# A change to a kernel

A Trainium2 kernel in Tile for eight cores. Each change is traced through the code before it is run; then its result is given, and at the end why.

## The inputs

From the reference program:

~~~python
kernel_name = 'mk_macaron_d1_jaxref_r8_e05bc9'
~~~

The reference program's inputs, by name, type and shape, before any split over the cores:

~~~text
L0_attn_x: bfloat16 [2, 1024, 128]
L0_attn_Wq: bfloat16 [128, 1024]
L0_attn_Wk: bfloat16 [128, 1024]
L0_attn_Wv: bfloat16 [128, 1024]
L0_attn_W_pre_th: bfloat16 [16, 16]
L0_attn_W_post_th: bfloat16 [16, 16]
L0_attn_mem_k: bfloat16 [16, 4, 64]
L0_attn_mem_v: bfloat16 [16, 4, 64]
L0_attn_head_scale_params: bfloat16 [1, 16, 1, 1]
L0_attn_Wg: bfloat16 [128, 1024]
L0_attn_bg: bfloat16 [1024]
L0_attn_Wo: bfloat16 [1024, 128]
L0_ffn_w_gate: bfloat16 [352, 128]
L0_ffn_w_up: bfloat16 [352, 128]
L0_ffn_w_down: bfloat16 [128, 352]
~~~

## The kernel

This version passes the check below. Parts that the changes do not touch are left out, as marked.

~~~python
from statistics import NormalDist
import concourse.bass as bass
import concourse.tile as tile
from concourse import mybir
F32 = mybir.dt.float32
BF = mybir.dt.bfloat16
FP = mybir.dt.float16
I32 = mybir.dt.int32
ALU = mybir.AluOpType
ACT = mybir.ActivationFunctionType
AX = mybir.AxisListType
PSUM = bass.MemoryType.PSUM
KIT = 5
NEG = -30000.0
MAGIC = 1.5 * 2.0 ** 22
RG = 16
ALL = [list(range(8))]
ORDER = [0, 1, 4, 5, 6, 7, 2, 3]
ACTIVE = 3
AGE = 0.15
TARGET = 59.5
def input_shard_spec() -> dict[str, tuple]:
    every = ("core_a", "core_b", "hbm")
    return {"L0_ffn_w_gate": (every, None), "L0_ffn_w_up": (every, None), "L0_ffn_w_down": (every, None)}
def width(rg):
    return 68 + 64 * rg
INF = 1e9
class Clock:
    bufs = {"big": 3, "small": 2}
    def __init__(self):
        self.free = {e: 0.0 for e in "TVAGS"}
        self.ready = {}
        self.rel = {r: [0.0] * n for r, n in self.bufs.items()}
        self.n = {r: 0 for r in self.bufs}
    def alloc(self, ring):
        i = self.n[ring] % self.bufs[ring]
        self.n[ring] += 1
        at, self.rel[ring][i] = self.rel[ring][i], INF
        return (ring, i, at)
    def release(self, h, at):
        self.rel[h[0]][h[1]] = at
    def start(self, eng, reads, rings):
        t = max([self.free[eng]] + [self.ready.get(r, INF if r[0] == "!" else 0.0) for r in reads])
        n = dict(self.n)
        for r in rings:
            t = max(t, self.rel[r][n[r] % self.bufs[r]])
            n[r] += 1
        return t
    def run(self, eng, cost, reads=(), write=None, at=0.0):
        t = max(self.start(eng, reads, ()), at if at < INF else 0.0) + cost
        self.free[eng] = t
        if write is not None:
            self.ready[write] = t + 0.13
        return t + 0.1
class K:
    def __init__(self, tc, ins, out):
        self.tc, self.nc, self.ins, self.out = tc, tc.nc, ins, out
        self.clk = Clock()
    def ptile(self, ring, shape, dtype, name):
        return (self.big if ring == "big" else self.small).tile(shape, dtype, tag=ring, name=name), self.clk.alloc(ring)
    def evac(self, dst, src, w, reads, write, accum=None, at=0.0):
        nc, clk = self.nc, self.clk
        ca, cv = 0.19 + w * 0.000833 + (0.09 if accum is not None else 0), 0.07 + w * 0.00104 + (0.06 if accum is not None else 0)
        if max(clk.free["A"], 0) + ca <= clk.free["V"] + cv:
            if accum is None:
                nc.scalar.copy(dst, src)
            else:
                nc.scalar.activation(dst, src, ACT.Identity, accum_out=accum)
            return clk.run("A", ca, reads, write, at)
        if accum is None:
            nc.vector.tensor_copy(out=dst, in_=src)
        else:
            nc.vector.tensor_scalar(out=dst, in0=src, scalar1=1.0, scalar2=0.0, op0=ALU.mult, op1=ALU.add, accum_out=accum)
        return clk.run("V", cv, reads, write, at)
    def quant(self, pool, x, P, T, out, tag):
        nc, V = self.nc, self.nc.vector
        nb = T // 16
        xb = x.rearrange("p (b k) -> p b k", k=16)
        s = pool.tile([P, nb], F32, name="qs" + tag)
        rs = pool.tile([P, nb], F32, name="qr" + tag)
        v = pool.tile([P, T], F32, name="qv" + tag)
        a = pool.tile([P, T], F32, name="qa" + tag)
        V.tensor_reduce(out=s[:], in_=xb, axis=AX.X, op=ALU.max, apply_absolute_value=True)
        V.tensor_scalar(out=s[:], in0=s[:], scalar1=1.0 / 6.0, scalar2=1e-12, op0=ALU.mult, op1=ALU.max)
        V.reciprocal(out=rs[:], in_=s[:])
        V.scalar_tensor_tensor(out=v[:].rearrange("p (b k) -> p b k", k=16), in0=xb, scalar=1.0 - 2.0 ** -22,
                               in1=rs[:].unsqueeze(2).broadcast_to([P, nb, 16]), op0=ALU.mult, op1=ALU.mult)
        V.tensor_scalar(out=a[:].bitcast(I32), in0=v[:].bitcast(I32), scalar1=0x7F800000, scalar2=None,
                        op0=ALU.bitwise_and)
        V.tensor_scalar(out=a[:], in0=a[:], scalar1=1.0, scalar2=MAGIC, op0=ALU.max, op1=ALU.mult)
        V.tensor_tensor(out=v[:], in0=v[:], in1=a[:], op=ALU.add)
        V.tensor_tensor(out=v[:], in0=v[:], in1=a[:], op=ALU.subtract)
        V.tensor_tensor(out=out.rearrange("p (b k) -> p b k", k=16), in0=v[:].rearrange("p (b k) -> p b k", k=16),
                        in1=s[:].unsqueeze(2).broadcast_to([P, nb, 16]), op=ALU.mult)
    def rsqrt(self, pool, x, P, n, tag):
        V = self.nc.vector
        y = pool.tile([P, n], F32, name="ry" + tag)
        u = pool.tile([P, n], F32, name="ru" + tag)
        V.tensor_scalar(out=y[:].bitcast(I32), in0=x.bitcast(I32), scalar1=-0.5, scalar2=1597463007.0, op0=ALU.mult, op1=ALU.add)
        for _ in range(3):
            V.scalar_tensor_tensor(out=u[:], in0=x, scalar=-0.5, in1=y[:], op0=ALU.mult, op1=ALU.mult)
            V.tensor_tensor(out=u[:], in0=u[:], in1=y[:], op=ALU.mult)
            V.scalar_tensor_tensor(out=y[:], in0=u[:], scalar=1.5, in1=y[:], op0=ALU.add, op1=ALU.mult)
        return y
    def layernorm(self, pool, x, n, out, tag, act):
        nc, V = self.nc, self.nc.vector
        st = pool.tile([128, n, 6], F32, name="st" + tag)
        mv = pool.tile([128, n, 2], F32, name="mv" + tag)
        ve = pool.tile([128, n], F32, name="ve" + tag)
# ... lines 110 to 113 left out
        V.tensor_scalar(out=ve[:], in0=mv[:, :, 1], scalar1=1e-5, scalar2=None, op0=ALU.add)
        if act:
            r = pool.tile([128, n], F32, name="rr" + tag)
# ... lines 117 to 123 left out
    def ffn(self, pool, x, tag, dst, act):
        nc, V, clk = self.nc, self.nc.vector, self.clk
        k = "ffn" + tag
        ln = pool.tile([128, 1, 128], F32, name="ln" + tag)
        self.layernorm(pool, x, 1, ln, tag, act)
        clk.run("V", 2.2, (k,), k)
        yield "V", (k,), ()
        xq = pool.tile([128, 128], F32, name="xq" + tag)
        self.quant(pool, ln[:, 0, :], 128, 128, xq[:], "x" + tag)
        clk.run("V", 2.7, (k,), k)
        yield "T", (k,), ("small",)
        tp, hd = self.ptile("small", [128, 128], F32, "tpx")
        nc.tensor.transpose(tp[:], xq[:], self.idf[:])
        clk.run("T", 0.3, (k,), k)
        xT = pool.tile([128, 128], F32, name="xT" + tag)
        nc.scalar.copy(xT[:], tp[:])
        clk.release(hd, clk.run("A", 0.3, (k,), k))
        yield "T", (k,), ("big",)
        wg, wu = self.fw[:, :, 0:44], self.fw[:, :, 44:88]
        gu, hd = self.ptile("big", [128, 1024], F32, "gu")
        nc.tensor.matmul(gu[:, 0:352], lhsT=xT[:], rhs=wg, start=True, stop=True)
        nc.tensor.matmul(gu[:, 512:864], lhsT=xT[:], rhs=wu, start=True, stop=True)
        clk.run("T", 1.5, (k,), k)
        h = pool.tile([128, 352], F32, name="h" + tag)
        hq = pool.tile([128, 352], F32, name="hq" + tag)
        th = pool.tile([128, 352], F32, name="th" + tag)
        nc.scalar.activation(th[:], gu[:, 0:352], ACT.Tanh, scale=0.5)
        clk.run("A", 0.5, (k,), k)
        yield "V", (k,), ()
        V.scalar_tensor_tensor(out=th[:], in0=th[:], scalar=1.0, in1=gu[:, 0:352], op0=ALU.add, op1=ALU.mult)
        V.scalar_tensor_tensor(out=h[:], in0=th[:], scalar=0.5, in1=gu[:, 512:864], op0=ALU.mult, op1=ALU.mult)
        clk.release(hd, clk.run("V", 1.0, (k,), k))
        self.quant(pool, h[:], 128, 352, hq[:], "h" + tag)
        clk.run("V", 4.0, (k,), k)
        yield "T", (k,), ("small",)
        hp, hd = self.ptile("small", [128, 4, 128], F32, "tph")
        for c in range(4):
            nc.tensor.transpose(hp[0:88, c, :], hq[:, 88 * c:88 * (c + 1)], self.idf[:])
        clk.run("T", 1.0, (k,), k)
        hT = pool.tile([128, 4, 128], F32, name="hT" + tag)
        nc.scalar.copy(hT[0:88], hp[0:88])
        clk.release(hd, clk.run("A", 0.6, (k,), k))
        yield "T", (k,), ("small",)
        dn, hd = self.ptile("small", [128, 128], F32, "dn")
        for c in range(4):
            o = 88 + 32 * (c % 2) + 16 * (c // 2)
            nc.tensor.matmul(dn[:], lhsT=hT[0:88, c, :], rhs=self.fw[0:88, :, o:o + 16], start=(c == 0), stop=(c == 3))
        clk.run("T", 1.0, (k,), k)
        dst(dn)
        clk.release(hd, clk.run("V", 0.3, (k,), k))
    def build(self):
        tc, nc = self.tc, self.nc
        with tc.tile_pool(name="const", bufs=1) as const, \
                tc.tile_pool(name="big", bufs=3, space=PSUM) as self.big, \
                tc.tile_pool(name="small", bufs=2, space=PSUM) as self.small:
            self.const = const
            with tc.tile_pool(name="fr", bufs=1) as self.fr:
                self.loads()
                self.front()
            with tc.tile_pool(name="work", bufs=1, reuse_waits="tile") as self.work:
                self.attention()
    def loads(self):
        tc, nc, ins, const, fr = self.tc, self.nc, self.ins, self.const, self.fr
        V, G = nc.vector, nc.gpsimd
        pid = nc.sync.partition_id()
        xs = ins["L0_attn_x"].rearrange("b (t p c) d -> c b p t d", c=4, p=128)
        self.xi = const.tile([128, 2, 128], BF, name="xi")
        nc.sync.dma_start(out=self.xi[:], in_=xs[bass.ds(pid % 4, 1), bass.ds(pid // 4, 1)].rearrange("o q p t d -> p (o q t) d"))
        self.wraw = fr.tile([128, 304], BF, name="wraw")
        G.memset(self.wraw[:], 0.0)
        nc.scalar.dma_start(out=self.wraw[0:44, 0:128], in_=ins["L0_ffn_w_gate"][:, :])
        nc.scalar.dma_start(out=self.wraw[44:88, 0:128], in_=ins["L0_ffn_w_up"][:, :])
        for h in range(2):
            nc.scalar.dma_start(out=self.wraw[16 * h:16 * h + 16, 128:304], in_=ins["L0_ffn_w_down"][:, 176 * h:176 * h + 176])
        self.W = {}
        for k in ("Wk", "Wq", "Wv", "Wg"):
            self.W[k] = const.tile([128, 1024], BF, name=k)
            nc.sync.dma_start(out=self.W[k][:], in_=ins["L0_attn_" + k][:, :])
        self.wpre = const.tile([16, 16], BF, name="wpre")
        nc.scalar.dma_start(out=self.wpre[:], in_=ins["L0_attn_W_pre_th"][:, :])
        self.wpost = const.tile([16, 16], BF, name="wpost")
        nc.scalar.dma_start(out=self.wpost[:], in_=ins["L0_attn_W_post_th"][:, :])
        self.mk = const.tile([32, 2, 64], BF, name="mk")
# ... lines 207 to 209 left out
        self.mvs = const.tile([4, 16, 64], BF, name="mvs")
        nc.sync.dma_start(out=self.mvs[:], in_=ins["L0_attn_mem_v"].rearrange("h n d -> n h d"))
        self.hs = const.tile([16, 1], BF, name="hs")
        nc.scalar.dma_start(out=self.hs[:], in_=ins["L0_attn_head_scale_params"].rearrange("o h a b -> h (o a b)"))
        self.bg8 = const.tile([8, 128], BF, name="bg8")
        nc.scalar.dma_start(out=self.bg8[:], in_=ins["L0_attn_bg"].rearrange("(c p) -> c p", p=128))
        self.Wo = const.tile([128, 8, 128], BF, name="Wo")
        nc.sync.dma_start(out=self.Wo[:], in_=ins["L0_attn_Wo"].rearrange("(c p) n -> p c n", p=128))
        idf = self.idf = const.tile([128, 128], F32, name="idf")
        G.memset(idf[:], 1.0)
        G.affine_select(out=idf[:], in_=idf[:], compare_op=ALU.is_equal, fill=0.0, base=0, pattern=[[-1, 128]], channel_multiplier=1)
        self.ident = const.tile([128, 128], FP, name="ident")
        G.tensor_copy(out=self.ident[:], in_=idf[:])
        self.identb = const.tile([128, 128], BF, name="identb")
        G.tensor_copy(out=self.identb[:], in_=idf[:])
        self.blk = const.tile([128, 8, 16], BF, name="blk")
        G.memset(self.blk[:], 0.0)
        for g in range(2):
            for ch in range(8):
                G.memset(self.blk[64 * g:64 * g + 64, ch, 2 * ch + g:2 * ch + g + 1], 1.0)
        self.selk = const.tile([64, 16, 64], BF, name="selk")
        G.memset(self.selk[:], 0.0)
        G.tensor_copy(out=self.selk[0:16], in_=idf[0:16, 0:16].unsqueeze(2).broadcast_to([16, 16, 64]))
        G.tensor_copy(out=self.selk[32:48], in_=idf[32:48, 32:48].unsqueeze(2).broadcast_to([16, 16, 64]))
        self.QB = const.tile([128, 8, RG, 2, 16], FP, name="QB")
        G.memset(self.QB[:], 0.0)
        self.hl = [[const.tile([64, 128], BF, name="hl%d%d" % (t, w)) for w in range(2)] for t in range(2)]
# ... lines 237 to 239 left out
    def ffn_weights(self):
        tc, nc, fr, const = self.tc, self.nc, self.fr, self.const
        wq = fr.tile([128, 304], F32, name="wq")
        self.quant(fr, self.wraw[:], 128, 304, wq[:], "w")
        yield
        pay = fr.tile([128, 152], F32, name="pay")
        nc.gpsimd.memset(pay[:], 0.0)
        tp = self.small.tile([128, 152], F32, tag="small", name="tpw")
        nc.tensor.transpose(tp[:, 0:88], wq[0:88, 0:128], self.idf[0:88, 0:88])
        for j in range(2):
            nc.tensor.transpose(tp[0:88, 88 + 32 * j:120 + 32 * j], wq[0:32, 128 + 88 * j:216 + 88 * j], self.idf[0:32, 0:32])
        nc.scalar.copy(pay[:, 0:88], tp[:, 0:88])
        nc.scalar.copy(pay[0:88, 88:152], tp[0:88, 88:152])
        self.fw = const.tile([128, 8, 152], F32, name="fw")
# ... lines 254 to 258 left out
    def consts(self):
        tc, nc, const = self.tc, self.nc, self.const
        V, G = nc.vector, nc.gpsimd
        idf = self.idf
        E = const.tile([128, 16], F32, name="E")
        V.tensor_reduce(out=E[:], in_=idf[:].rearrange("p (g i) -> p i g", i=16), axis=AX.X, op=ALU.add)
        wsc = const.tile([16, 2, 16], F32, name="wsc")
        hsf = const.tile([16, 1], F32, name="hsf")
# ... lines 267 to 269 left out
        sel = const.tile([16, 16, 16], F32, name="sel")
# ... lines 271 to 273 left out
        for which in range(2):
            pt = self.small.tile([16, 16], F32, tag="small", name="pt")
            nc.tensor.matmul(pt[:], lhsT=wsc[:, which, :], rhs=idf[0:16, 0:16], start=True, stop=True)
            wT = const.tile([16, 16], F32, name="wT%d" % which)
            nc.scalar.copy(wT[:], pt[:])
            px = self.small.tile([128, 2, 16], F32, tag="small", name="px")
            for a in range(2):
                nc.tensor.matmul(px[:, a, :], lhsT=sel[:, 8 * a:8 * a + 8, :].rearrange("p g i -> p (g i)"), rhs=wT[:], start=True, stop=True)
            pxs = const.tile([128, 2, 16], F32, name="pxs%d" % which)
            nc.scalar.copy(pxs[:], px[:])
            row = []
            for a in range(2):
                m = const.tile([128, 16, 16], FP, name="mix%d%d" % (which, a))
# ... lines 287 to 291 left out
        s4 = const.tile([128, 1], F32, name="s4")
        iot = const.tile([128, 16], F32, name="iot")
        G.iota(iot[:], pattern=[[4, 16]], base=0, channel_multiplier=0, allow_small_or_imprecise_dtypes=True)
        cv = const.tile([128, 4], F32, name="cv")
        G.iota(cv[:], pattern=[[1, 4]], base=0, channel_multiplier=0, allow_small_or_imprecise_dtypes=True)
        iou = const.tile([128, 64], F32, name="iou")
# ... lines 298 to 300 left out
        junk = const.tile([128, 16], F32, name="junk16")
        V.tensor_tensor(out=junk[:], in0=iot[:], in1=E[:], op=ALU.mult)
        V.tensor_reduce(out=s4[:], in_=junk[:], axis=AX.X, op=ALU.add)
        V.tensor_tensor(out=s4[:], in0=s4[:], in1=cv[:, bass.ds(vpid % 4, 1)], op=ALU.add)
        self.zmask = const.tile([128, 64], FP, name="zmask")
        V.tensor_scalar(out=self.zmask[:], in0=iou[:], scalar1=s4[:], scalar2=NEG, op0=ALU.is_gt, op1=ALU.mult)
        yield
        pb = self.small.tile([128, 8], F32, tag="small", name="pb")
        nc.tensor.matmul(pb[:], lhsT=self.bg8[:], rhs=self.identb[0:8, 0:8], start=True, stop=True)
        self.bgh = const.tile([128, 8], F32, name="bgh")
        nc.scalar.activation(self.bgh[:], pb[:], ACT.Copy, scale=0.5)
        mk = self.mk
        ss = const.tile([32, 2], F32, name="mkss")
        mj = const.tile([32, 64], F32, name="mkj")
        for g in range(2):
            V.scalar_tensor_tensor(out=mj[:], in0=mk[:, g, :], scalar=1.0, in1=mk[:, g, :], op0=ALU.mult, op1=ALU.mult, accum_out=ss[:, g:g + 1])
        V.tensor_scalar(out=ss[:], in0=ss[:], scalar1=1e-24, scalar2=None, op0=ALU.max)
        nc.scalar.activation(ss[:], ss[:], ACT.Sqrt)
        V.reciprocal(out=ss[:], in_=ss[:])
        yield
        mkn = const.tile([32, 128], FP, name="mkn")
        for g in range(2):
            V.tensor_scalar(out=mkn[:, 64 * g:64 * g + 64], in0=mk[:, g, :], scalar1=ss[:, g:g + 1], scalar2=None, op0=ALU.mult)
        pm = self.small.tile([128, 32], FP, tag="small", name="pm")
        nc.tensor.transpose(pm[:], mkn[:], self.ident[0:32, 0:32])
        self.kmem = const.tile([128, 8, 4], FP, name="kmem")
        nc.scalar.copy(self.kmem[:], pm[:].rearrange("p (c n) -> p c n", n=4))
        self.cc = {n: const.tile([128, 32], F32, name="c" + n) for n in ("fix", "inv", "f", "sl", "thr", "ja", "jb")}
        cc = self.cc
        V.tensor_scalar(out=cc["fix"][:], in0=s4[:].broadcast_to([128, 32]), scalar1=-63.0, scalar2=NEG, op0=ALU.add, op1=ALU.mult)
        V.memset(cc["fix"][:, 30:32], 0.0)
        nd = NormalDist()
        for rg in range(RG):
# ... lines 334 to 336 left out
            N = n1 + 32.0
# ... lines 338 to 347 left out
        V.tensor_tensor(out=cc["inv"][:], in0=cc["inv"][:], in1=s4[:].broadcast_to([128, 32]), op=ALU.add)
        V.memset(cc["inv"][:, 30:32], 964.0)
        V.reciprocal(out=cc["inv"][:], in_=cc["inv"][:])
        self.iota8 = const.tile([128, 8], F32, name="iota8")
        G.iota(self.iota8[:], pattern=[[1, 8]], base=0, channel_multiplier=0, allow_small_or_imprecise_dtypes=True)
        yield
    def count_on_act(self, rg, b):
        return b == 1 and rg % 2 == 1
    def normed(self, wname, xT, hl, out, scale):
        nc, V, fr = self.nc, self.nc.vector, self.fr
        clk, k = self.clk, "norm%s%d" % (wname, id(hl))
        yield "T", (k,), ("big", "small")
        ps, hd = self.ptile("big", [128, 8, 128], F32, "pj")
        sq = fr.tile([128, 8, 128], BF, name="sq", bufs=2)
# ... lines 362 to 367 left out
        pss, hds = self.ptile("small", [16, 128], F32, "pss")
# ... lines 369 to 371 left out
        r = fr.tile([16, 128], F32, name="rn", bufs=2)
        V.tensor_scalar(out=r[:], in0=pss[:], scalar1=1e-24, scalar2=None, op0=ALU.max)
# ... lines 374 to 377 left out
        V.reciprocal(out=r[:], in_=r[:])
        V.tensor_copy(out=hl[0:16], in_=r[:])
        V.tensor_tensor(out=hl[32:48], in0=r[:], in1=hl[0:16], op=ALU.subtract)
        clk.run("V", 1.4, (k,), k)
        rb, hdr = self.ptile("big", [128, 8, 128], F32, "pj")
# ... lines 383 to 385 left out
        rbs = fr.tile([128, 8, 128], F32, name="rbs", bufs=2)
# ... lines 387 to 389 left out
        V.tensor_tensor(out=out, in0=ps[:], in1=rbs[:], op=ALU.mult)
        clk.release(hd, clk.run("V", 1.2, (k,), k))
    def allgather(self, out, src):
        tc = self.tc
        with tc.collective(replica_groups=ALL, shared_outs=[out], sems=1) as cc:
            (recv,) = cc.sems
            cc.remote_dma_broadcast_einops(out, src, remote_sem=recv, repeat="R p f -> S p R f")
            cc.wait_inc(recv, 16, acquire=[out])
    def front_half(self, t):
        tc, nc, const, fr = self.tc, self.nc, self.const, self.fr
        V = nc.vector
        tg = "f%d" % t
        x0 = const.tile([128, 1, 128], F32, name="x0" + tg)
        V.tensor_copy(out=x0[:, 0, :], in_=self.xi[:, t, :])
        x1 = const.tile([128, 1, 128], F32, name="x1" + tg)
        self.x1.append(x1)
        def fin(dn):
            V.scalar_tensor_tensor(out=x1[:, 0, :], in0=dn[:], scalar=0.5, in1=x0[:, 0, :], op0=ALU.mult, op1=ALU.add)
        yield from self.ffn(fr, x0, tg, fin, True)
        k, clk = "fh" + tg, self.clk
        ln2 = fr.tile([128, 1, 128], FP, name="ln2" + tg)
# ... lines 411 to 413 left out
        tp, hd = self.ptile("small", [128, 128], FP, "tp2")
        nc.tensor.transpose(tp[:], ln2[:, 0, :], self.ident[:])
        xT = const.tile([128, 128], FP, name="xTo" + tg)
# ... lines 417 to 419 left out
        kn = fr.tile([128, 1024], FP, name="kn" + tg)
        yield from self.normed("Wk", xT[:], self.hl[t][0], kn[:].rearrange("p (c m) -> p c m", c=8), 1.0)
        exk = fr.tile([128, 8, 1024], FP, name="exk")
        self.allgather(exk[:], kn[:])
        exx = fr.tile([128, 8, 128], FP, name="exx" + tg)
        self.allgather(exx[:], xT[:])
        clk.ready["exk" + tg] = clk.free["V"] + 7.5
        qn = fr.tile([128, 8, 128], FP, name="qn")
# ... lines 428 to 433 left out
        pm, hd = self.ptile("small", [128, 2, 8, 4], F32, "prm")
# ... lines 435 to 440 left out
        rm = const.tile([128, 2, 8, 4], FP, name="rawmem%d" % t)
# ... lines 442 to 445 left out
        kz = const.tile([128, 4, 8, 128], FP, name="kz%d" % t)
        V.tensor_copy(out=kz[:].rearrange("p c h m -> p c (h m)"), in_=exk[:, bass.ds(self.vb * 4, 4), :])
        clk.run("V", 1.2, ("exk" + tg,), "!kz%d" % t)
        self.kz.append(kz)
        V.tensor_copy(out=self.XT[:, 4 + 512 * t:4 + 512 * t + 512].rearrange("p (r c i) -> p c r i", c=4, i=16),
                      in_=exx[:, bass.ds(self.vb * 4, 4), :].rearrange("p c (r i) -> p c r i", i=16))
        clk.run("V", 0.5, (), "!XT%d" % t)
    def front(self):
        nc, const = self.nc, self.const
        self.x1, self.xTo, self.rawmem, self.kz = [], [], [], []
        self.XT = const.tile([128, 1028], FP, name="XT")
        nc.gpsimd.memset(self.XT[:, 0:4], 0.0)
        self.v = const.tile([128, 9, 1024], FP, name="v")
# ... lines 459 to 463 left out
        live, step = [half0, cst, self.half1], 0
        while live:
            for g in list(live):
                if g is self.half1 and step < 2:
                    continue
                if next(g, self) is self:
                    live.remove(g)
            step += 1
    def values(self):
        nc, V, const, clk = self.nc, self.nc.vector, self.const, self.clk
        self.gate = const.tile([128, 8, 256], FP, name="gate")
        for jc in range(9):
            n = 128 if jc < 8 else 4
            yield "T", ("!XT0",) + (("!XT1",) if jc >= 4 else ()), ("big",)
            ps, hd = self.ptile("big", [128, 1024], F32, "pv")
            for hh in range(2):
                nc.tensor.matmul(ps[0:n, 512 * hh:512 * hh + 512], lhsT=self.XT[:, 128 * jc:128 * jc + n], rhs=self.W["Wv"][:, 512 * hh:512 * hh + 512], start=True, stop=True)
            clk.run("T", 0.5, (), "v", hd[2])
            clk.release(hd, self.evac(self.v[0:n, jc, :], ps[0:n, :], 1024, ("v",), "!v%d" % jc))
            if jc == 0:
                nc.gpsimd.tensor_copy(out=self.v[0:4, 0, :], in_=self.mvs[:].rearrange("p h d -> p (h d)"))
            if jc not in (3, 8):
                continue
            t = int(jc == 8)
            yield "T", (), ("big",)
            ps, hd = self.ptile("big", [128, 8, 128], F32, "pj")
            for ch in range(8):
                nc.tensor.matmul(ps[:, ch, :], lhsT=self.W["Wg"][:, 128 * ch:128 * ch + 128], rhs=self.xTo[t][:], start=True, stop=True)
            clk.run("T", 0.6, (), "v", hd[2])
            for ch in range(8):
                nc.scalar.activation(self.gate[:, ch, 128 * t:128 * t + 128], ps[:, ch, :], ACT.Tanh, bias=self.bgh[:, ch:ch + 1], scale=0.5)
            clk.release(hd, clk.run("A", 2.4, ("v",), "v"))
            nc.gpsimd.tensor_scalar(out=self.gate[:, :, 128 * t:128 * t + 128], in0=self.gate[:, :, 128 * t:128 * t + 128], scalar1=1.0, scalar2=1.0, op0=ALU.add, op1=ALU.mult)
            clk.run("G", 1.2, ("v",), "!gate%d" % t)
    def raw(self, rg, st):
        nc, work, clk = self.nc, self.work, self.clk
        w = 64 * (rg + 1)
        raws = []
        for a in range(2):
            yield "T", ("!kz%d" % (rg // 8), "!rm%d" % (rg // 8)), ("big",)
            raw = work.tile([128, 1024], FP, name="raw", tag="raw", bufs=5)
            ps, hd = self.ptile("big", [128, 1024], F32, "psr")
            for t in range(1 + (rg >= 8)):
                nz = min(8, rg + 1 - 8 * t)
                for c in range(4):
                    ch = 4 * a + c
                    nc.tensor.matmul(ps[32 * c:32 * c + 32, 512 * t:512 * t + 64 * nz],
                                     lhsT=self.QB[:, ch, rg].rearrange("p g i -> p (g i)"),
                                     rhs=self.kz[t][:, :, ch, 0:16 * nz].rearrange("p c (r i) -> p r c i", i=16),
                                     start=True, stop=True, tile_position=(0, 32 * c))
            key = "raw%d%d" % (rg, a)
            clk.run("T", 0.1 + w * 0.00045, (), key, hd[2])
            clk.release(hd, self.evac(raw[:, 0:w], ps[:, 0:w], w, (key,), key))
            raws.append(raw)
        st["raw"][rg] = raws
    def mixed(self, rg, st):
        nc, V, work, clk = self.nc, self.nc.vector, self.work, self.clk
        w, n1 = width(rg), 64 * rg + 4
        pieces = [(0, min(w, 1024))] + ([(1024, w)] if w > 1024 else [])
        raws, X, S, M = st["raw"].pop(rg), st["X"][rg], st["S"], st["M"]
        col0 = 2 * (rg % 2)
        for b in range(2):
            col = col0 + b
            kx = "X%d%d" % (rg, b)
            yield "T", ("raw%d0" % rg, "raw%d1" % rg), ("big", "small")[:len(pieces)]
            for (p0, p1) in pieces:
                ring = "big" if p0 == 0 else "small"
                ps, hd = self.ptile(ring, [128, 1024 if p0 == 0 else 64], F32, "psm")
                for s0 in range(p0, p1, 512):
                    s1 = min(p1, s0 + 512)
                    z0, z1 = max(s0, n1), s1
                    zone = z1 > z0
                    for a in range(2):
                        lhsT = self.mix[0][a][:, 8 * b:8 * b + 8, :].rearrange("p h i -> p (h i)")
                        f = s0
                        if s0 == 0:
                            f = 4
                            nc.tensor.matmul(ps[:, 0:4], lhsT=lhsT, rhs=self.rawmem[rg // 8][:, a, rg % 8, :], start=(a == 0), stop=False)
                        nc.tensor.matmul(ps[:, f - p0:s1 - p0], lhsT=lhsT, rhs=raws[a][:, f - 4:s1 - 4], start=(a == 0 and s0 > 0),
                                         stop=(a == 1 and not zone))
                    if zone:
                        nc.tensor.matmul(ps[:, z0 - p0:z1 - p0], lhsT=self.ident[:], rhs=self.zmask[:, z0 - n1:z1 - n1], start=False, stop=True)
                clk.run("T", 0.1 + 2 * (p1 - p0) * 0.00042, (), kx, hd[2])
                if p0 == 0:
                    e1 = w if w <= 1024 else n1
                    at = self.evac(X[b][:, 0:e1], ps[:, 0:e1], e1, (kx,), kx, accum=S[:, col:col + 1])
                    if p1 > e1:
                        at = self.evac(X[b][:, e1:p1], ps[:, e1:p1], p1 - e1, (), kx)
                else:
                    at = self.evac(X[b][:, p0:p1], ps[:, 0:p1 - p0], p1 - p0, (), kx)
                clk.release(hd, at)
        for b in range(2):
            kx = "X%d%d" % (rg, b)
            yield "V", (kx,), ()
            junkv = work.tile([128, 1028], FP, name="junkv", bufs=2)
            V.tensor_scalar(out=junkv[:, 0:w], in0=X[b][:, 0:w], scalar1=1.0, scalar2=None, op0=ALU.mult, op1=ALU.max,
                            accum_out=M[:, col0 + b:col0 + b + 1])
            clk.run("V", 0.08 + w * 0.00065, (), "M%d%d" % (rg, b))
    def attention(self):
        tc, nc, const, work, clk = self.tc, self.nc, self.const, self.work, self.clk
        self.x2 = const.tile([128, 2, 128], F32, name="x2")
        with tc.tile_pool(name="att", bufs=1, reuse_waits="tile") as att:
            self.att = att
            self.AT = att.tile([128, 9, 16, 128], FP, name="AT")
            self.og = att.tile([128, 8, 256], FP, name="og")
            self.done, self.ready, self.fins = set(), [], []
            now = max(clk.free.values())
            for e in clk.free:
                clk.free[e] = now
            started = 0
            live = []
            def add(g):
                live.append([g, next(g)])
            add(self.values())
            while live or started < len(ORDER):
                while started < len(ORDER) and started - ACTIVE < 0 or \
                        started < len(ORDER) and all(g in self.done for g in ORDER[:started - ACTIVE + 1]):
                    add(self.chain(ORDER[started]))
                    started += 1
                best = min(range(len(live)), key=lambda i: clk.start(*live[i][1]) + AGE * i)
                if clk.start(*live[best][1]) >= INF:
                    raise RuntimeError("no stream can go on: %s" % [(x[0].__name__, x[1]) for x in live])
# ... lines 586 to 595 left out
    def chain(self, gi):
        nc, V, work = self.nc, self.nc.vector, self.work
        rgs = [2 * gi, 2 * gi + 1]
        st = {"gi": gi, "rgs": rgs, "X": {}, "raw": {}, "P": {}}
        for n in ("S", "M", "t", "acc", "sl", "u", "up", "d", "nM", "Z", "Z2"):
            st[n] = work.tile([128, 4], F32, name="b" + n, bufs=4)
        st["m8"] = work.tile([128, 4, 8], F32, name="bm8", bufs=4)
        st["v8"] = work.tile([128, 4, 8], F32, name="bv8", bufs=4)
        for i, rg in enumerate(rgs):
            st["X"][rg] = [self.att.tile([128, 1028], FP, name="X%d%d" % (i, b), bufs=ACTIVE) for b in range(2)]
        yield from self.raw(rgs[0], st)
        yield from self.raw(rgs[1], st)
        yield from self.mixed(rgs[0], st)
        yield from self.mixed(rgs[1], st)
        yield from self.search(st)
        yield from self.probs(st)
        self.done.add(gi)
        if gi ^ 1 in self.done:
            q = gi // 2
            yield from self.pv(q)
            if all(g in self.done for g in range(4 * (q // 2), 4 * (q // 2) + 4)):
                self.ready.append(q // 2)
    def search(self, st):
        nc, V, G, work, clk = self.nc, self.nc.vector, self.nc.gpsimd, self.work, self.clk
        rgs = st["rgs"]
        c0 = 2 if rgs[0] == 0 else 0
        g0 = 2 * rgs[0]
        cc = {n: self.cc[n][:, g0 + c0:g0 + 4] for n in self.cc}
        S, M, t, acc, sl, u, up, d, nM = (st[n][:, c0:4] for n in ("S", "M", "t", "acc", "sl", "u", "up", "d", "nM"))
        tiles = [(rg, b, 2 * i + b) for i, rg in enumerate(rgs) for b in range(2) if rg > 0]
        kt = "t%d" % st["gi"]
        yield "G", ["M%d%d" % (rg, b) for rg in rgs for b in range(2)], ()
        G.tensor_tensor(out=S, in0=S, in1=cc["fix"], op=ALU.add)
        G.tensor_tensor(out=S, in0=S, in1=cc["inv"], op=ALU.mult)
        G.tensor_tensor(out=S, in0=M, in1=S, op=ALU.subtract)
        G.tensor_tensor(out=d, in0=S, in1=cc["f"], op=ALU.mult)
        G.tensor_tensor(out=t, in0=M, in1=d, op=ALU.add)
        G.tensor_tensor(out=sl, in0=S, in1=cc["sl"], op=ALU.mult)
        clk.run("G", 1.35, (), kt)
        G.tensor_scalar(out=st["nM"][:], in0=st["M"][:], scalar1=-1.0, scalar2=1.0, op0=ALU.mult, op1=ALU.mult)
        clk.run("G", 0.15)
        if rgs[0] == 0:
            for b in range(2):
                neg = work.tile([128, 68], FP, name="neg", bufs=2)
# ... lines 640 to 643 left out
        for k in range(KIT):
            for rg, b, j in tiles:
                w = width(rg)
                X = st["X"][rg][b]
                if self.count_on_act(rg, b):
                    yield "A", (kt,), ()
                    junka = work.tile([128, 1028], FP, name="junka", bufs=1)
                    nc.scalar.activation(junka[:, 0:w], X[:, 0:w], ACT.Sign, bias=st["t"][:, j:j + 1], scale=-1.0, accum_out=st["acc"][:, j:j + 1])
                    clk.run("A", 0.3 + w * 0.000833, (kt,), kt + "a%d" % j)
                else:
                    yield "V", (kt,), ()
                    junkv = work.tile([128, 1028], FP, name="junkv", bufs=2)
                    V.tensor_scalar(out=junkv[:, 0:w], in0=X[:, 0:w], scalar1=st["t"][:, j:j + 1], scalar2=0.0, op0=ALU.is_lt, op1=ALU.add,
                                    accum_out=st["acc"][:, j:j + 1])
                    clk.run("V", 0.08 + w * 0.00065, (kt,), kt + "a%d" % j)
            ka = [kt + "a%d" % j for _, _, j in tiles]
            yield "G", ka, ()
            if k < KIT - 1:
                G.tensor_tensor(out=u, in0=acc, in1=cc["thr"], op=ALU.subtract)
                if k > 0:
                    G.tensor_tensor(out=d, in0=u, in1=up, op=ALU.mult)
                    G.tensor_scalar(out=d, in0=d, scalar1=0.0, scalar2=-0.4, op0=ALU.is_lt, op1=ALU.mult)
                    G.tensor_scalar(out=d, in0=d, scalar1=1.0, scalar2=1.0, op0=ALU.add, op1=ALU.mult)
                    G.tensor_tensor(out=sl, in0=sl, in1=d, op=ALU.mult)
                G.tensor_tensor(out=d, in0=u, in1=sl, op=ALU.mult)
                G.tensor_tensor(out=t, in0=t, in1=d, op=ALU.add)
                u, up = up, u
                clk.run("G", 1.9 if k else 0.8, (), kt)
            else:
                G.tensor_tensor(out=u, in0=acc, in1=cc["ja"], op=ALU.mult)
                G.tensor_tensor(out=u, in0=u, in1=cc["jb"], op=ALU.add)
                clk.run("G", 0.4, (), kt + "u")
        ms, pss = {}, {}
        def mask(x):
            rg, b, j = x
            w = width(rg)
            yield "V", (kt,), ()
            ms[j] = m = work.tile([128, 1028], FP, name="m", bufs=4)
            V.tensor_scalar(out=m[:, 0:w], in0=st["X"][rg][b][:, 0:w], scalar1=st["t"][:, j:j + 1], scalar2=NEG, op0=ALU.is_ge, op1=ALU.mult)
            clk.run("V", 0.07 + w * 0.00033, (kt,), kt + "m%d" % j)
        def add(x):
            rg, b, j = x
            wl = min(width(rg), 1024)
            yield "T", (kt + "m%d" % j,), ("big",)
            pss[j] = ps, hd = self.ptile("big", [128, 1024], F32, "psf")
            for s0 in range(0, wl, 512):
                s1 = min(wl, s0 + 512)
                nc.tensor.matmul(ps[:, s0:s1], lhsT=self.ident[:], rhs=st["X"][rg][b][:, s0:s1], start=True, stop=False)
                nc.tensor.matmul(ps[:, s0:s1], lhsT=self.ident[:], rhs=ms[j][:, s0:s1], start=False, stop=True)
            clk.run("T", 0.1 + wl * 0.00084, (kt + "m%d" % j,), kt + "p%d" % j, hd[2])
        def top(x):
            rg, b, j = x
            w = width(rg)
            yield "V", (kt + "p%d" % j,), ()
            ps, hd = pss[j]
            if w <= 1024:
                V.max(out=st["m8"][:, j, :], in_=ps[:, 0:w])
            else:
                mm = work.tile([128, 12], F32, name="mm", bufs=2)
                V.max(out=mm[:, 0:8], in_=ps[:])
                V.tensor_tensor(out=mm[:, 8:12], in0=st["X"][rg][b][:, 1024:w], in1=ms[j][:, 1024:w], op=ALU.add)
                V.max(out=st["m8"][:, j, :], in_=mm[:])
            clk.release(hd, clk.run("V", 0.07 + w * 0.00104, (kt + "p%d" % j,), kt + "q"))
        n = len(tiles)
        for i in range(n + 2):
            if i < n:
                yield from mask(tiles[i])
            if 0 < i <= n:
                yield from add(tiles[i - 1])
            if i > 1:
                yield from top(tiles[i - 2])
        yield "V", (kt + "q", kt + "u"), ()
        n = 4 - c0
        v8, m8 = st["v8"][:, c0:4, :], st["m8"][:, c0:4, :]
        V.tensor_tensor(out=v8, in0=self.iota8[:].unsqueeze(1).broadcast_to([128, n, 8]), in1=u.unsqueeze(2).broadcast_to([128, n, 8]), op=ALU.is_gt)
        V.scalar_tensor_tensor(out=v8, in0=v8, scalar=1e5, in1=m8, op0=ALU.mult, op1=ALU.add)
        V.tensor_reduce(out=d, in_=v8, axis=AX.X, op=ALU.min)
        V.tensor_tensor(out=t, in0=t, in1=d, op=ALU.min)
        clk.run("V", 0.8, (), kt)
    def probs(self, st):
        nc, V, work, clk = self.nc, self.nc.vector, self.work, self.clk
        rgs = st["rgs"]
        kt = "t%d" % st["gi"]
        tiles = [(rg, a, 2 * i + a) for i, rg in enumerate(rgs) for a in range(2)]
        ms, Ps, Rs = {}, {}, {}
        def mask(x):
            rg, a, j = x
            w = width(rg)
            yield "V", (kt,), ()
            ms[j] = m = work.tile([128, 1028], FP, name="m", bufs=4)
            V.tensor_scalar(out=m[:, 0:w], in0=st["X"][rg][a][:, 0:w], scalar1=st["t"][:, j:j + 1], scalar2=NEG, op0=ALU.is_lt, op1=ALU.mult)
            clk.run("V", 0.07 + w * 0.00033, (kt,), kt + "n%d" % j)
        def expo(x):
            rg, a, j = x
            w = width(rg)
            nch = (w + 127) // 128
            wp = min(128 * nch, 1024) if w <= 1024 else w
            pieces = [(0, min(w, 1024))] + ([(1024, w)] if w > 1024 else [])
            yield "T", (kt + "n%d" % j,), ("big", "small")[:len(pieces)]
            Ps[j] = P = work.tile([128, 1028], FP, name="P", bufs=6)
            if wp > w:
                nc.gpsimd.memset(P[:, w:wp], 0.0)
            X = st["X"][rg][a]
            kp = kt + "e%d" % j
            for pi, (p0, p1) in enumerate(pieces):
                ring = "big" if p0 == 0 else "small"
                ps, hd = self.ptile(ring, [128, 1024 if p0 == 0 else 64], F32, "pse")
                for s0 in range(p0, p1, 512):
                    s1 = min(p1, s0 + 512)
                    nc.tensor.matmul(ps[:, s0 - p0:s1 - p0], lhsT=self.ident[:], rhs=X[:, s0:s1], start=True, stop=False)
                    nc.tensor.matmul(ps[:, s0 - p0:s1 - p0], lhsT=self.ident[:], rhs=ms[j][:, s0:s1], start=False, stop=True)
                clk.run("T", 0.1 + (p1 - p0) * 0.00084, (kt + "n%d" % j,), kp, hd[2])
                nc.scalar.activation(P[:, p0:p1], ps[:, 0:p1 - p0], ACT.Exp, bias=st["nM"][:, j:j + 1], accum_out=st["Z2" if pi else "Z"][:, j:j + 1])
                clk.release(hd, clk.run("A", 0.28 + (p1 - p0) * 0.000833, (kp,), kp))
        def recip(rg):
            j = 2 * (rg % 2)
            yield "V", (kt + "e%d" % j, kt + "e%d" % (j + 1)), ()
            Z = st["Z"][:, j:j + 2]
            if width(rg) > 1024:
                V.tensor_tensor(out=Z, in0=Z, in1=st["Z2"][:, j:j + 2], op=ALU.add)
            V.reciprocal(out=Z, in_=Z)
            clk.run("V", 0.15, (kt + "e%d" % (j + 1),), kt + "z")
            for a in range(2):
                Rs[j + a] = Rz = work.tile([128, 256], FP, name="Rz", bufs=8)
                nc.gpsimd.tensor_scalar(out=Rz[:], in0=self.mix[1][a][:].rearrange("p h i -> p (h i)"), scalar1=st["Z"][:, j + a:j + a + 1], scalar2=1.0, op0=ALU.mult, op1=ALU.mult)
                clk.run("G", 0.4, (kt + "z",), kt + "r%d" % rg)
        def post(rg):
            w = width(rg)
            nch = (w + 127) // 128
            wp = min(128 * nch, 1024) if w <= 1024 else w
            qi = ORDER.index(st["gi"]) // 2
            il = 64 * (qi % 2) + 16 * (rg % 4)
            j0 = 2 * (rg % 2)
            for jc in range(0, nch, 2):
                yield "T", (kt + "r%d" % rg,) + (("!pv%d" % (qi - 2),) if qi > 1 else ()), ("small",)
                ps, hd = self.ptile("small", [128, 2, 256], F32, "psa")
                two = min(2, nch - jc)
                kk = 128
                for q in range(two):
                    c0 = 128 * (jc + q)
                    kk = min(128, wp - c0)
                    for a in range(2):
                        nc.tensor.matmul(ps[0:kk, q, :], lhsT=Ps[j0 + a][:, c0:c0 + kk], rhs=Rs[j0 + a][:], start=(a == 0), stop=(a == 1))
                ka = kt + "at"
                clk.run("T", 0.05 + two * 0.23, (), ka, hd[2])
                clk.release(hd, self.evac(self.AT[0:kk, jc:jc + two, :, il:il + 16], ps[0:kk, 0:two, :].rearrange("p q (h i) -> p q h i", i=16),
                                          256 * two, (ka,), "AT%d" % (qi % 2)))
        for i in range(5):
            if i < 4:
                yield from mask(tiles[i])
            if i > 0:
                yield from expo(tiles[i - 1])
            if i == 3:
                yield from recip(rgs[0])
        yield from post(rgs[0])
        yield from recip(rgs[1])
        yield from post(rgs[1])
    def pv(self, q):
        nc, V, clk = self.nc, self.nc.vector, self.clk
        rgs = range(4 * q, 4 * q + 4)
        qi = ORDER.index(2 * q) // 2
        l0 = 64 * (qi % 2)
        nch = (width(rgs[-1]) + 127) // 128
        ka = "AT%d" % (qi % 2)
        need = ["!v%d" % jc for jc in range(nch)] + [ka]
        yield "T", need, ("small",)
        O, hd = self.ptile("small", [128, 8, 64], F32, "O")
        for h in range(16):
            if h in (4, 8, 12):
                yield "T", need, ()
            hp, half = h // 2, h % 2
            for jc in range(nch):
                f = 16 * [i for i, r in enumerate(rgs) if width(r) > 128 * jc][0]
                K = 128 if jc < 8 else 4
                nc.tensor.matmul(O[64 * half:64 * half + 64, hp, f:64], lhsT=self.v[0:K, jc, 64 * h:64 * h + 64],
                                 rhs=self.AT[0:K, jc, h, l0 + f:l0 + 64], start=(jc == 0), stop=(jc == nch - 1))
            clk.run("T", 0.05 * nch, (ka,), "O%d" % q)
        clk.ready["!pv%d" % qi] = 0.0
        yield "V", ("O%d" % q, "!gate%d" % (q // 2)), ()
        V.tensor_tensor(out=self.og[:, :, 64 * q:64 * q + 64], in0=self.gate[:, :, 64 * q:64 * q + 64], in1=O[:], op=ALU.mult)
        clk.release(hd, clk.run("V", 0.65, (), "og"))
    def finish(self, t):
        tc, nc, work, clk = self.tc, self.nc, self.work, self.clk
        V = nc.vector
        yield "T", ("og",), ("small",)
        y, hd = self.ptile("small", [128, 128], F32, "y")
        for hp in range(8):
            nc.tensor.matmul(y[:], lhsT=self.og[:, hp, 128 * t:128 * t + 128], rhs=self.Wo[:, hp, :], start=(hp == 0), stop=(hp == 7))
        clk.run("T", 0.5, (), "ffne")
        V.scalar_tensor_tensor(out=self.x2[:, t, :], in0=y[:], scalar=0.5, in1=self.x1[t][:, 0, :], op0=ALU.mult, op1=ALU.add)
        clk.release(hd, clk.run("V", 0.3, ("ffne",), "ffne"))
        res = self.const.tile([128, 128], BF, name="res%d" % t)
        def fin(dn):
            V.scalar_tensor_tensor(out=res[:], in0=dn[:], scalar=0.5, in1=self.x2[:, t, :], op0=ALU.mult, op1=ALU.add)
        yield "V", ("ffne",), ()
        yield from self.ffn(work, self.x2[:, t:t + 1, :], "e", fin, len(self.fins) == 1)
        self.fins.append(t)
        ev = self.const.tile([128, 8, 128], BF, name="ev%d" % t)
        self.allgather(ev[:], res[:])
        o = self.out.rearrange("b (t p c) d -> b t p c d", c=4, p=128)
        for b in range(2):
            nc.sync.dma_start(out=o[b, t], in_=ev[:, 4 * b:4 * b + 4, :])
def kernel(tc, ins, outs):
    K(tc, ins, outs[0]).build()
~~~

## The check

Each version is built for the chip and then run in the instruction-level simulator with its race detector on. The run must end, and the outputs must be finite and agree with the reference within bounds. A version can fail by a data race, a semaphore race, a deadlock, NaN or inf, wrong values, a read of memory that it has not written, or a refusal by the build. The simulator fills memory that was never written with NaN and refuses most reads of bytes that still belong to an earlier tile. Tile gives a tile its slot at its first write; tiles of one tag take their slots in the order in which the code first writes them, while other ready work may be reordered; a deadlock over slots is found when the kernel is built.

## Change 1, to the kernel above

~~~diff
--- before.py
+++ after.py
@@ -16,7 +16,7 @@
 RG = 16
 ALL = [list(range(8))]
 ORDER = [0, 1, 4, 5, 6, 7, 2, 3]
-ACTIVE = 3
+ACTIVE = 4
 AGE = 0.15
 TARGET = 59.5
 def input_shard_spec() -> dict[str, tuple]:
@@ -26,7 +26,7 @@
     return 68 + 64 * rg
 INF = 1e9
 class Clock:
-    bufs = {"big": 3, "small": 2}
+    bufs = {"big": 3, "small": 2, "raw": 5, "m": 5, "P": 6}
     def __init__(self):
         self.free = {e: 0.0 for e in "TVAGS"}
         self.ready = {}
@@ -197,7 +197,7 @@
             nc.scalar.dma_start(out=self.wraw[16 * h:16 * h + 16, 128:304], in_=ins["L0_ffn_w_down"][:, 176 * h:176 * h + 176])
         self.W = {}
         for k in ("Wk", "Wq", "Wv", "Wg"):
-            self.W[k] = const.tile([128, 1024], BF, name=k)
+            self.W[k] = (fr if k in ("Wk", "Wq") else const).tile([128, 1024], BF, name=k)
             nc.sync.dma_start(out=self.W[k][:], in_=ins["L0_attn_" + k][:, :])
         self.wpre = const.tile([16, 16], BF, name="wpre")
         nc.scalar.dma_start(out=self.wpre[:], in_=ins["L0_attn_W_pre_th"][:, :])
@@ -227,7 +227,7 @@
         for g in range(2):
             for ch in range(8):
                 G.memset(self.blk[64 * g:64 * g + 64, ch, 2 * ch + g:2 * ch + g + 1], 1.0)
-        self.selk = const.tile([64, 16, 64], BF, name="selk")
+        self.selk = fr.tile([64, 16, 64], BF, name="selk")
         G.memset(self.selk[:], 0.0)
         G.tensor_copy(out=self.selk[0:16], in_=idf[0:16, 0:16].unsqueeze(2).broadcast_to([16, 16, 64]))
         G.tensor_copy(out=self.selk[32:48], in_=idf[32:48, 32:48].unsqueeze(2).broadcast_to([16, 16, 64]))
@@ -500,7 +500,8 @@
         w = 64 * (rg + 1)
         raws = []
         for a in range(2):
-            yield "T", ("!kz%d" % (rg // 8), "!rm%d" % (rg // 8)), ("big",)
+            yield "T", ("!kz%d" % (rg // 8), "!rm%d" % (rg // 8)), ("big", "raw")
+            hr = clk.alloc("raw")
             raw = work.tile([128, 1024], FP, name="raw", tag="raw", bufs=5)
             ps, hd = self.ptile("big", [128, 1024], F32, "psr")
             for t in range(1 + (rg >= 8)):
@@ -514,7 +515,7 @@
             key = "raw%d%d" % (rg, a)
             clk.run("T", 0.1 + w * 0.00045, (), key, hd[2])
             clk.release(hd, self.evac(raw[:, 0:w], ps[:, 0:w], w, (key,), key))
-            raws.append(raw)
+            raws.append((raw, hr))
         st["raw"][rg] = raws
     def mixed(self, rg, st):
         nc, V, work, clk = self.nc, self.nc.vector, self.work, self.clk
@@ -539,7 +540,7 @@
                         if s0 == 0:
                             f = 4
                             nc.tensor.matmul(ps[:, 0:4], lhsT=lhsT, rhs=self.rawmem[rg // 8][:, a, rg % 8, :], start=(a == 0), stop=False)
-                        nc.tensor.matmul(ps[:, f - p0:s1 - p0], lhsT=lhsT, rhs=raws[a][:, f - 4:s1 - 4], start=(a == 0 and s0 > 0),
+                        nc.tensor.matmul(ps[:, f - p0:s1 - p0], lhsT=lhsT, rhs=raws[a][0][:, f - 4:s1 - 4], start=(a == 0 and s0 > 0),
                                          stop=(a == 1 and not zone))
                     if zone:
                         nc.tensor.matmul(ps[:, z0 - p0:z1 - p0], lhsT=self.ident[:], rhs=self.zmask[:, z0 - n1:z1 - n1], start=False, stop=True)
@@ -552,6 +553,8 @@
                 else:
                     at = self.evac(X[b][:, p0:p1], ps[:, 0:p1 - p0], p1 - p0, (), kx)
                 clk.release(hd, at)
+        for _, hr in raws:
+            clk.release(hr, clk.free["T"])
         for b in range(2):
             kx = "X%d%d" % (rg, b)
             yield "V", (kx,), ()
@@ -603,10 +606,9 @@
         st["v8"] = work.tile([128, 4, 8], F32, name="bv8", bufs=4)
         for i, rg in enumerate(rgs):
             st["X"][rg] = [self.att.tile([128, 1028], FP, name="X%d%d" % (i, b), bufs=ACTIVE) for b in range(2)]
-        yield from self.raw(rgs[0], st)
-        yield from self.raw(rgs[1], st)
-        yield from self.mixed(rgs[0], st)
-        yield from self.mixed(rgs[1], st)
+        for rg in rgs:
+            yield from self.raw(rg, st)
+            yield from self.mixed(rg, st)
         yield from self.search(st)
         yield from self.probs(st)
         self.done.add(gi)
@@ -673,12 +675,13 @@
                 G.tensor_tensor(out=u, in0=acc, in1=cc["ja"], op=ALU.mult)
                 G.tensor_tensor(out=u, in0=u, in1=cc["jb"], op=ALU.add)
                 clk.run("G", 0.4, (), kt + "u")
-        ms, pss = {}, {}
+        ms, pss, hm = {}, {}, {}
         def mask(x):
             rg, b, j = x
             w = width(rg)
-            yield "V", (kt,), ()
-            ms[j] = m = work.tile([128, 1028], FP, name="m", bufs=4)
+            yield "V", (kt,), ("m",)
+            hm[j] = clk.alloc("m")
+            ms[j] = m = work.tile([128, 1028], FP, name="m", bufs=5)
             V.tensor_scalar(out=m[:, 0:w], in0=st["X"][rg][b][:, 0:w], scalar1=st["t"][:, j:j + 1], scalar2=NEG, op0=ALU.is_ge, op1=ALU.mult)
             clk.run("V", 0.07 + w * 0.00033, (kt,), kt + "m%d" % j)
         def add(x):
@@ -703,15 +706,17 @@
                 V.max(out=mm[:, 0:8], in_=ps[:])
                 V.tensor_tensor(out=mm[:, 8:12], in0=st["X"][rg][b][:, 1024:w], in1=ms[j][:, 1024:w], op=ALU.add)
                 V.max(out=st["m8"][:, j, :], in_=mm[:])
-            clk.release(hd, clk.run("V", 0.07 + w * 0.00104, (kt + "p%d" % j,), kt + "q"))
+            at = clk.run("V", 0.07 + w * 0.00104, (kt + "p%d" % j,), kt + "q")
+            clk.release(hd, at)
+            clk.release(hm[j], at)
         n = len(tiles)
-        for i in range(n + 2):
+        for i in range(n + 1):
             if i < n:
                 yield from mask(tiles[i])
-            if 0 < i <= n:
-                yield from add(tiles[i - 1])
-            if i > 1:
-                yield from top(tiles[i - 2])
+            if i > 0:
+                yield from top(tiles[i - 1])
+            if i < n:
+                yield from add(tiles[i])
         yield "V", (kt + "q", kt + "u"), ()
         n = 4 - c0
         v8, m8 = st["v8"][:, c0:4, :], st["m8"][:, c0:4, :]
@@ -725,12 +730,13 @@
         rgs = st["rgs"]
         kt = "t%d" % st["gi"]
         tiles = [(rg, a, 2 * i + a) for i, rg in enumerate(rgs) for a in range(2)]
-        ms, Ps, Rs = {}, {}, {}
+        ms, Ps, Rs, hm, hP = {}, {}, {}, {}, {}
         def mask(x):
             rg, a, j = x
             w = width(rg)
-            yield "V", (kt,), ()
-            ms[j] = m = work.tile([128, 1028], FP, name="m", bufs=4)
+            yield "V", (kt,), ("m",)
+            hm[j] = clk.alloc("m")
+            ms[j] = m = work.tile([128, 1028], FP, name="m", bufs=5)
             V.tensor_scalar(out=m[:, 0:w], in0=st["X"][rg][a][:, 0:w], scalar1=st["t"][:, j:j + 1], scalar2=NEG, op0=ALU.is_lt, op1=ALU.mult)
             clk.run("V", 0.07 + w * 0.00033, (kt,), kt + "n%d" % j)
         def expo(x):
@@ -739,7 +745,8 @@
             nch = (w + 127) // 128
             wp = min(128 * nch, 1024) if w <= 1024 else w
             pieces = [(0, min(w, 1024))] + ([(1024, w)] if w > 1024 else [])
-            yield "T", (kt + "n%d" % j,), ("big", "small")[:len(pieces)]
+            yield "T", (kt + "n%d" % j,), ("big", "small")[:len(pieces)] + ("P",)
+            hP[j] = clk.alloc("P")
             Ps[j] = P = work.tile([128, 1028], FP, name="P", bufs=6)
             if wp > w:
                 nc.gpsimd.memset(P[:, w:wp], 0.0)
@@ -755,6 +762,7 @@
                 clk.run("T", 0.1 + (p1 - p0) * 0.00084, (kt + "n%d" % j,), kp, hd[2])
                 nc.scalar.activation(P[:, p0:p1], ps[:, 0:p1 - p0], ACT.Exp, bias=st["nM"][:, j:j + 1], accum_out=st["Z2" if pi else "Z"][:, j:j + 1])
                 clk.release(hd, clk.run("A", 0.28 + (p1 - p0) * 0.000833, (kp,), kp))
+            clk.release(hm[j], clk.free["T"])
         def recip(rg):
             j = 2 * (rg % 2)
             yield "V", (kt + "e%d" % j, kt + "e%d" % (j + 1)), ()
@@ -788,16 +796,15 @@
                 clk.run("T", 0.05 + two * 0.23, (), ka, hd[2])
                 clk.release(hd, self.evac(self.AT[0:kk, jc:jc + two, :, il:il + 16], ps[0:kk, 0:two, :].rearrange("p q (h i) -> p q h i", i=16),
                                           256 * two, (ka,), "AT%d" % (qi % 2)))
-        for i in range(5):
-            if i < 4:
-                yield from mask(tiles[i])
-            if i > 0:
-                yield from expo(tiles[i - 1])
-            if i == 3:
-                yield from recip(rgs[0])
-        yield from post(rgs[0])
-        yield from recip(rgs[1])
-        yield from post(rgs[1])
+            for a in range(2):
+                clk.release(hP[j0 + a], clk.free["T"])
+        for i, rg in enumerate(rgs):
+            yield from mask(tiles[2 * i])
+            yield from mask(tiles[2 * i + 1])
+            yield from expo(tiles[2 * i])
+            yield from expo(tiles[2 * i + 1])
+            yield from recip(rg)
+            yield from post(rg)
     def pv(self, q):
         nc, V, clk = self.nc, self.nc.vector, self.clk
         rgs = range(4 * q, 4 * q + 4)
@@ -838,7 +845,7 @@
         yield "V", ("ffne",), ()
         yield from self.ffn(work, self.x2[:, t:t + 1, :], "e", fin, len(self.fins) == 1)
         self.fins.append(t)
-        ev = self.const.tile([128, 8, 128], BF, name="ev%d" % t)
+        ev = work.tile([128, 8, 128], BF, name="ev%d" % t)
         self.allgather(ev[:], res[:])
         o = self.out.rearrange("b (t p c) d -> b t p c d", c=4, p=128)
         for b in range(2):
~~~

### Trace

1. The hunks in order.
 - `ACTIVE` goes 3 to 4: more live chains, and the four X tags get 4 buffers each.
 - `Clock.bufs` gains "raw": 5, "m": 5, "P": 6.
 - Wk, Wq and selk move from `const` to `fr`.
 - `raw` yields on and allocates ring "raw"; `raws` holds pairs; `mixed` reads `raws[a][0]` and releases the handles.
 - The chain order becomes raw, mixed, raw, mixed.
 - `mask` in `search` and `probs` uses ring "m" with `bufs=5`.
 - The search loop becomes mask(i), top(i-1), add(i).
 - `expo` allocates ring "P"; `post` releases it; `probs` runs each rg whole.
 - `ev` moves from `const` to `work`.

2. Chains and per-chain tiles. With `started` = 4 the guard asks that `ORDER[:1]` be done, and with 5 that `ORDER[:2]` be done. At most four chains are unfinished. X has 4 buffers per tag and the b-tiles have `bufs=4`. The fifth chain (gi 6) starts only after chain 0 has run `self.done.add(gi)`, which follows all its reads of X, S, t and Z. Besides its own PSUM tile O, `pv` reads only AT, v and gate. The four slots suffice.

3. Moved weights. Are Wk, Wq or selk read after `fr` closes? Wk is named in `yield from self.normed("Wk", ...)` in `front_half`. Wv and Wg, read in `values`, stay in `const`. The uses of Wq and selk fall among lines left out. `while live` in `front` drains all three generators before `fr` ends, and `normed` itself takes tiles from `fr`. No printed line of `attention` or its streams names the three. Their writes follow them under the same names.

4. `ev` in `work`. Peers write these bytes remotely, and the bytes may have belonged to an `fr` tile or be reused. Can a fast peer write too early? `allgather` declares `shared_outs=[out]` and waits with `acquire=[out]`, so the collective's ready signals from this core precede peers' writes. `exk` has one name, so one slot, for t = 0 and t = 1 within `fr`, which uses the same protection. The output DMAs read `ev` after the wait. `ev0` and `ev1` are separate tags. Closed.

5. Tuples and ring names. `raws.append((raw, hr))` is matched by `raws[a][0]` and by `for _, hr in raws`; no other printed line reads `raws`. `("big", "small")[:len(pieces)] + ("P",)` is a flat tuple, and `Clock.start` finds all names in `rel`. Each `alloc` follows its yield directly.

6. Search loop by hand, n = 4. i=0: mask 0, add 0. i=1: mask 1, top 0, add 1. i=4: top 3 only. `pss[j]` and `ms[j]` exist before `top(j)` reads them. For chain 0, n = 2: i=2 gives top 1. The width-1028 case reads `ms[j][:, 1024:w]` before `clk.release(hm[j], at)`. Data flow is right.

7. Probs. For i=0: masks 0 and 1, expo 0 and 1, recip, post. `recip(rg)` uses `j = 2 * (rg % 2)`, which matches tiles 2i and 2i+1 since rgs[0] is even. Z columns j, j+1 are written by both expo calls first. The zeroed tail `P[:, w:wp]` is still filled before `post` reads it. rg 15 has w = 1028: Z2 is written for both columns.

8. Ring "raw". A chain holds its first raw while asking for its second. Chain A takes slots 0, 1, B takes 2, 3, C takes 4; C's second wants slot 0, freed by A's `mixed`. That proceeds, since `mixed` needs only big/small buffers, which are released before the next yield. A stall needs four allocations by others between a chain's two. Equal starts are broken by `AGE * i`, so a chain normally takes both together. It is not excluded on paper, only unlikely.

9. Rings "m" and "big". In `search` a chain holds one big from `add(i)` to `top(i)` and asks for one m between. Could four chains close a cycle? With m slots held by W, X, Y, Z and bigs held in order Y, X, Z: X takes the fifth m and finishes, then slot 0 (W) is next for m and Y's big is next for big; W wants the big and Y wants the m. That would raise `no stream can go on`. The case shown has all four chains in the search tail together with mask order unlike add order. Chains wait for different keys, and the oldest is favoured, so this stays a possibility only. The loop in `attention` continues, after the picking line, in lines left out.

10. Ring "P" and AT. Chain 6 waits on `!pv0` in `post` while holding two P slots. `!pv0` needs chain 1 done. Chain 6 begins only after chain 0 is done, and chain 1 (widths 196 and 260) was started with chain 0 and is far ahead, so it should have its P slots earlier. The same reading holds for chain 2 behind chain 5.

11. Slots at build. If tracing completes, every m, raw and P tile's last read stands in the code before the first write of the tile that reuses its slot. First writes of one tag keep code order, so the earliest unissued instruction can always go: no build deadlock through these tags. Rz (8 slots) is tied to P pairs, of which at most three are live; a clash would need an extreme order.

12. Space in the attention phase, bytes per partition.
 - `const`, main items: QB 8192, kz 16384, v 18432, fw 4864, gate 4096, Wv+Wg 4096, XT 2056, mvs 2048, Wo 2048, mix 2048; with the small ones about 75690.
 - `att`: AT 36864, og 4096, X 16 × 2056 = 32896; sum 73856.
 - `work`: raw 10240, m 10280, P 12336, junkv and junka 6168, Rz 4096, ffn and quant tiles about 11900, ev 4096, small ones; about 61200.
 - Total about 210750. Padding to 32 bytes adds about 1650 and layernorm about 190: near 212600.
 - The Trainium skill gives about 208 KiB usable, 212992. It fits by a few hundred bytes, with a few tiles possibly among unseen lines. The growth is +8224 for X and +2056 for m, offset by 6144 moved out.

13. Operands. No new instruction form appears: gpsimd still touches only SBUF, and no PSUM shape changes. The order change in `search` alters no PSUM tile's shape, only how many bigs a chain holds at once: one instead of two. The big ring is unchanged.

14. Weighing. No certain fault was found. The remaining risks are the narrow SBUF margin (step 12) and a ring cycle among four chains (steps 8 to 10), both possible and neither shown. The riskiest new access is the remote write into `ev` in reused `work` memory, closed by `shared_outs=[out]` with `acquire=[out]`. The forecast is that the version passes.

Verdict before the run: it passes the check (chance of passing: 66 in 100).

### Result

The version passed the check.

## Why change 1 passed

A near version deadlocked:

~~~text
concourse.bass_interp.DeadlockException: Deadlock detected!
Tile P_1745 (needed by I-1746, InstMemset from kernel.py::745) is waiting for a slot of tag 'P' (without tag= or offset=, a tile's tag is its name) of pool 'work' (bufs=6); all of that tag's slots are held by P_1465, P_1473, P_1481, P_1498, P_1727, P_1735.
Tile raw_1288 (needed by I-1298, InstTensorCopy from kernel.py::66) is waiting for a slot of tag 'raw' (without tag= or offset=, a tile's tag is its name) of pool 'work' (bufs=5); all of that tag's slots are held by raw_1151, raw_1174, raw_1235, raw_1246, raw_1277.
[cut]
~~~

From that version to this one (the hunks that bear on the fault; 5 others are left out):

~~~diff
--- before.py
+++ after.py
@@ -27,5 +27,5 @@
 INF = 1e9
 class Clock:
-    bufs = {"big": 3, "small": 2}
+    bufs = {"big": 3, "small": 2, "raw": 5, "m": 5, "P": 6}
     def __init__(self):
         self.free = {e: 0.0 for e in "TVAGS"}
@@ -501,5 +501,6 @@
         raws = []
         for a in range(2):
-            yield "T", ("!kz%d" % (rg // 8), "!rm%d" % (rg // 8)), ("big",)
+            yield "T", ("!kz%d" % (rg // 8), "!rm%d" % (rg // 8)), ("big", "raw")
+            hr = clk.alloc("raw")
             raw = work.tile([128, 1024], FP, name="raw", tag="raw", bufs=5)
             ps, hd = self.ptile("big", [128, 1024], F32, "psr")
@@ -515,5 +516,5 @@
             clk.run("T", 0.1 + w * 0.00045, (), key, hd[2])
             clk.release(hd, self.evac(raw[:, 0:w], ps[:, 0:w], w, (key,), key))
-            raws.append(raw)
+            raws.append((raw, hr))
         st["raw"][rg] = raws
     def mixed(self, rg, st):
@@ -553,4 +554,6 @@
                     at = self.evac(X[b][:, p0:p1], ps[:, 0:p1 - p0], p1 - p0, (), kx)
                 clk.release(hd, at)
+        for _, hr in raws:
+            clk.release(hr, clk.free["T"])
         for b in range(2):
             kx = "X%d%d" % (rg, b)
@@ -604,8 +607,7 @@
         for i, rg in enumerate(rgs):
             st["X"][rg] = [self.att.tile([128, 1028], FP, name="X%d%d" % (i, b), bufs=ACTIVE) for b in range(2)]
-        yield from self.raw(rgs[0], st)
-        yield from self.raw(rgs[1], st)
-        yield from self.mixed(rgs[0], st)
-        yield from self.mixed(rgs[1], st)
+        for rg in rgs:
+            yield from self.raw(rg, st)
+            yield from self.mixed(rg, st)
         yield from self.search(st)
         yield from self.probs(st)
@@ -740,5 +746,6 @@
             wp = min(128 * nch, 1024) if w <= 1024 else w
             pieces = [(0, min(w, 1024))] + ([(1024, w)] if w > 1024 else [])
-            yield "T", (kt + "n%d" % j,), ("big", "small")[:len(pieces)]
+            yield "T", (kt + "n%d" % j,), ("big", "small")[:len(pieces)] + ("P",)
+            hP[j] = clk.alloc("P")
             Ps[j] = P = work.tile([128, 1028], FP, name="P", bufs=6)
             if wp > w:
@@ -789,14 +797,13 @@
                 clk.release(hd, self.evac(self.AT[0:kk, jc:jc + two, :, il:il + 16], ps[0:kk, 0:two, :].rearrange("p q (h i) -> p q h i", i=16),
                                           256 * two, (ka,), "AT%d" % (qi % 2)))
-        for i in range(5):
-            if i < 4:
-                yield from mask(tiles[i])
-            if i > 0:
-                yield from expo(tiles[i - 1])
-            if i == 3:
-                yield from recip(rgs[0])
-        yield from post(rgs[0])
-        yield from recip(rgs[1])
-        yield from post(rgs[1])
+            for a in range(2):
+                clk.release(hP[j0 + a], clk.free["T"])
+        for i, rg in enumerate(rgs):
+            yield from mask(tiles[2 * i])
+            yield from mask(tiles[2 * i + 1])
+            yield from expo(tiles[2 * i])
+            yield from expo(tiles[2 * i + 1])
+            yield from recip(rg)
+            yield from post(rg)
     def pv(self, q):
         nc, V, clk = self.nc, self.nc.vector, self.clk
~~~

The place most exposed is the reuse of `raw` and `P` slots with four chains live. The deciding rule comes from the code and the checker's stated rule: Tile first-writes tiles of one tag in code order, so with each tile's last reader in the code before the write that reuses its slot, there is no build deadlock through these tags. `alloc` sets `self.rel[ring][i]` to `INF`, and `start` tests each ring named in the yield, so a stream asking for a held slot is not picked. `clk.release(hr, clk.free["T"])` and `clk.release(hP[j0 + a], clk.free["T"])` come only after the last reading matmuls are written.

The near version yielded on PSUM rings alone, made four raws and four P tiles per chain before consuming any pair, and so wrote new tiles ahead of the readers. Its message shows `P_1745` waiting on six held slots, and `raw_1288` waiting on five. The six ids likely are one chain's four and another's two; the message is cut, so the closing edge of the cycle is likely, not shown. Pairing `raw` with `mixed`, and two `expo` with `post`, cuts each chain's need to two. The version before the change had no such guard, and ran with `ACTIVE = 3`. The near version's deadlock was found at the build, so nothing reached a chip.

The trace in hindsight. Step 11 decided it: tracing that completes leaves every last read of an `m`, `raw` or `P` tile before the write that reuses its slot. The pass settles steps 8 to 10: tracing did not reach `no stream can go on`. It also settles step 12's narrow margin, since the build found space. Steps 3 and 12 rested partly on left-out lines, and step 8's "normally takes both together" was a guess. Step 4's ready signals were inferred, not printed. The trace's possible ring cycle is still possible in the code under another pick order; this order does not meet it.

To carry over. When more streams share slots of one tag, check that each tile's last reader is written in the code before the first write that reuses its slot, and how many slots one stream holds while asking for another.
